# A change to a kernel

A Trainium2 kernel in raw Bass. Each change is traced through the code before it is run; then its result is given, and at the end why.

## The inputs

From the reference program:

~~~python
kernel_name = 'mk_pixart_resid_d4_seqx_r8_5d45a4'
~~~

The reference program's inputs, by name, type and shape:

~~~text
x: float32 [4, 512, 128]
cond_1024: float32 [4, 128]
ctx_1024: float32 [4, 77, 128]
mask_BxS_bf0: bool [4, 512]
mask_BxS2_bf0: bool [4, 77]
L0_xcond_q_mu: float32 [1, 1, 128]
L0_xcond_q_logsig: float32 [1, 1, 128]
L0_xcond_lnkv_g: float32 [128]
L0_xcond_lnkv_b: float32 [128]
L0_xcond_lnq_g: float32 [128]
L0_xcond_lnq_b: float32 [128]
L0_xcond_lnm_g: float32 [128]
L0_xcond_lnm_b: float32 [128]
L0_xcond_lnp_g: float32 [128]
L0_xcond_lnp_b: float32 [128]
L0_xcond_wk: float32 [128, 128]
L0_xcond_bk: float32 [128]
L0_xcond_wv: float32 [128, 128]
L0_xcond_bv: float32 [128]
L0_xcond_wq: float32 [128, 128]
L0_xcond_bq: float32 [128]
L0_xcond_wu: float32 [128, 128]
L0_xcond_bu: float32 [128]
L0_xcond_w1: float32 [128, 128]
L0_xcond_b1: float32 [128]
L0_xcond_w2: float32 [128, 128]
L0_xcond_b2: float32 [128]
L0_ffn_uzman_embeddings: float32 [8, 128]
L0_ffn_W1: float32 [8, 128, 512]
L0_ffn_b1: float32 [8, 512]
L0_ffn_W2: float32 [8, 512, 128]
L0_ffn_b2: float32 [8, 128]
L0_ffn_onbellek_durumu: float32 [8]
L1_xcond_ln1_w: float32 [128]
L1_xcond_ln1_b: float32 [128]
L1_xcond_ln2_w: float32 [128]
L1_xcond_ln2_b: float32 [128]
L1_xcond_Wq: float32 [1024, 128]
L1_xcond_Wkv: float32 [2048, 128]
L1_xcond_Wo: float32 [128, 1024]
L1_ffn_W1: float32 [8, 128, 512]
L1_ffn_W2: float32 [8, 512, 128]
L1_ffn_Wg: float32 [128, 8]
L1_ffn_bg: float32 [8]
L2_xcond_attn1_wq: float32 [128, 1024]
L2_xcond_attn1_wk: float32 [128, 1024]
L2_xcond_attn1_wv: float32 [128, 1024]
L2_xcond_attn1_wo: float32 [1024, 128]
L2_xcond_attn1_bo: float32 [128]
L2_xcond_attn2_wq: float32 [128, 1024]
L2_xcond_attn2_wk: float32 [128, 1024]
L2_xcond_attn2_wv: float32 [128, 1024]
L2_xcond_attn2_wo: float32 [1024, 128]
L2_xcond_attn2_bo: float32 [128]
L2_xcond_ff_w1: float32 [128, 1024]
L2_xcond_ff_b1: float32 [1024]
L2_xcond_ff_w2: float32 [512, 128]
L2_xcond_ff_b2: float32 [128]
L2_xcond_norm1_w: float32 [128, 256]
L2_xcond_norm1_b: float32 [256]
L2_xcond_norm2_w: float32 [128, 256]
L2_xcond_norm2_b: float32 [256]
L2_xcond_norm3_w: float32 [128, 256]
L2_xcond_norm3_b: float32 [256]
L2_ffn_gate_w: float32 [16, 128]
L2_ffn_gate_b: float32 [16]
L2_ffn_We1: float32 [16, 128, 64]
L2_ffn_be1: float32 [16, 64]
L2_ffn_We2: float32 [16, 64, 128]
L2_ffn_be2: float32 [16, 128]
L2_ffn_We3: float32 [16, 128, 64]
L2_ffn_be3: float32 [16, 64]
L2_ffn_ws1: float32 [128, 128]
L2_ffn_bs1: float32 [128]
L2_ffn_ws2: float32 [128, 128]
L2_ffn_bs2: float32 [128]
L2_ffn_ws3: float32 [128, 128]
L2_ffn_bs3: float32 [128]
L3_xcond_n1_w: float32 [6, 256, 128]
L3_xcond_n1_b: float32 [6, 256]
L3_xcond_n2_w: float32 [6, 256, 128]
L3_xcond_n2_b: float32 [6, 256]
L3_xcond_n3_w: float32 [6, 256, 128]
L3_xcond_n3_b: float32 [6, 256]
L3_xcond_qkv_w: float32 [6, 384, 128]
L3_xcond_so_w: float32 [6, 128, 128]
L3_xcond_cq_w: float32 [6, 128, 128]
L3_xcond_ck_w: float32 [6, 128, 128]
L3_xcond_cv_w: float32 [6, 128, 128]
L3_xcond_co_w: float32 [6, 128, 128]
L3_xcond_f1_w: float32 [6, 512, 128]
L3_xcond_f1_b: float32 [6, 512]
L3_xcond_f2_w: float32 [6, 128, 512]
L3_xcond_f2_b: float32 [6, 128]
L3_ffn_w_router: float32 [128]
L3_ffn_W1: float32 [128, 512]
L3_ffn_b1: float32 [512]
L3_ffn_W2: float32 [512, 128]
L3_ffn_b2: float32 [128]
~~~

## The kernel

This version passes the check below. Parts that the changes do not touch are left out, as marked.

~~~python
import numpy as np
from contextlib import ExitStack
import concourse.bass as bass
from concourse import mybir
from concourse.alu_op_type import AluOpType as ALU
F32 = mybir.dt.float32
BF = mybir.dt.bfloat16
I32 = mybir.dt.int32
U32 = mybir.dt.uint32
U8 = mybir.dt.uint8
ACT = mybir.ActivationFunctionType
AX = mybir.AxisListType.X
NB, NCTX, NL = 4, 77, 6
# ... lines 14 to 30 left out
    def __init__(self, nc, ctx, name, by=1):
        self.nc, self.ctx, self.name, self.by = nc, ctx, name, by
# ... lines 33 to 38 left out
    def __call__(self, key=None, free=()):
# ... lines 40 to 50 left out
    def at(self, key):
        return self.value(self.tab.get(key, 0))
# ... lines 53 to 55 left out
    def wait_ge(self, sem, value):
        if value > self.seen.get(sem.name, 0):
            self.e.wait_ge(sem, value)
            self.seen[sem.name] = value
class Use:
    known = False
    def __init__(self, ap, before=(), t=0.0, parts=None):
        self.ap, self.before, self.freed, self.t, self.parts = ap, before, [], t, parts
    def clear(self):
        r = []
        for u in self.before:
            if u.before:
                assert u.freed or not Use.known, "a buffer is taken whose use does not end"
                r += [s.value(n) for s, n in u.freed]
        return r
class Bufs:
    def __init__(self, aps):
        self.free = [Use(a) for a in aps]
    def ready(self, n):
        return sorted(u.t for u in self.free)[n - 1] if len(self.free) >= n else None
    def take(self):
        prev = min(self.free, key=lambda u: u.t)
        self.free.remove(prev)
        return Use(prev.ap, prev.parts or [prev])
    def give(self, u, t=0.0):
        u.t = t
        self.free.append(u)
# ... lines 83 to 86 left out
        u.parts = last
# ... lines 88 to 99 left out
        free = [k for k in range(len(self.aps)) if not self.held[k]]
# ... lines 101 to 104 left out
        u.at = (k,)
# ... lines 106 to 118 left out
        return min((t for t, _ in self.times()), default=None)
# ... lines 120 to 122 left out
        u.at = (k, k + 1)
# ... lines 124 to 137 left out
        u.at = (k,)
# ... lines 139 to 142 left out
class Want:
    def __init__(self, chain, bufs=(), after=0.0, bulk=False):
        self.chain, self.bufs, self.after, self.bulk = chain, bufs, after, bulk
        self.kind = "".join(step[0] for step in chain) + ("b" if bulk else "")
# ... lines 147 to 154 left out
        self.bias = o["bias"]
# ... lines 156 to 164 left out
    def emit(self, *step):
        self.order.append(step)
    def spawn(self, gen, owner=None):
        self.live.append([gen, None, None, owner])
# ... lines 169 to 235 left out
class Count:
    def then_inc(self, *a):
        return self
# ... lines 239 to 243 left out
    def value_load(self, *a, **k):
        return 0
def build(nc, d, out):
    ctx = ExitStack()
    with ctx:
        def sb(name, shape, dt=F32):
            return ctx.enter_context(nc.sbuf_tensor(name, shape, dt))[tuple(slice(None) for _ in shape)]
        T, A, V, G = (Sem(nc, ctx, n) for n in ("pe", "act", "dve", "pool"))
        chan = {}
        def D(name):
            if name not in chan:
                chan[name] = Sem(nc, ctx, name, 16)
            return chan[name]
# ... lines 257 to 263 left out
        RT = sb("RT", [128, 16])
# ... lines 265 to 267 left out
        EQS = sb("EQS", [128, 128])
        EN = sb("EN", [8, 132])
        ONB = sb("ONB", [128, 8])
# ... lines 271 to 273 left out
        wA = sb("wA", [128, WA_COLS])
        wB = sb("wB", [128, WB_COLS])
# ... lines 276 to 283 left out
        def view(area, cols):
            r, o = {}, 0
            for name, width in cols:
# ... lines 287 to 296 stand in the diff
            pass
# ... lines 298 to 301 left out
        slots = [[nc.dram_tensor(f"{n}{i}", (2944, 128), F32, kind="Internal").ap() for n in ("zslots", "yslots")] for i in range(2)]
# ... lines 303 to 323 left out
            c.ar = sb(n + "ar", [128, ARENA])
# ... lines 325 to 359 left out
        for c in cos:
            a, o = c.ar, [9712]
            def small(n, o=o, a=a):
                o[0] += n
# ... lines 364 to 378 stand in the diff
                r.over, r.upto = (wide[:, 64 * k:64 * k + 64].rearrange("p (a b) -> p a b", a=8) for k in range(2))
                r.past = wide[:, 0:8 * nk].rearrange("p (k e) -> p k e", k=nk)
                r.own, r.ids = own_[:, 0:nk], ids[:, 0:nk].bitcast(I32)
                r.blocks, r.ends, r.base = (share[:, 8 * k:8 * k + 8] for k in range(3))
                r.rank = rank.rearrange("p (t e) -> p t e", t=8)
# ... lines 384 to 390 stand in the diff
        for c in cos:
            e, o = Co(), [2300]
            def cut(n, o=o, a=c.ar):
# ... lines 394 to 398 left out
            e.y, e.z, e.zT, e.ring = cut4(512, 4), Bufs([cut4(512, 4)]), Bufs([cut(512)]), Bufs([cut(512)])
            e.st, e.mv, e.ve, e.rs, e.sm = cut4(24, 4), cut4(8, 4), cut(4), cut(4), cut4(768, 12)
# ... lines 401 to 406 stand in the diff
        cx = Co()
        cx.st, cx.mv = (cos[0].ar[:, o:o + 4 * k].rearrange("p (t d) -> p t d", t=4) for o, k in ((10000, 6), (10024, 2)))
        cx.ve, cx.rs = cos[0].ar[:, 10032:10036], cos[0].ar[:, 10036:10040]
# ... lines 410 to 433 left out
        for e in six:
            f, o = Co(), [4960 * (e.i // 2)]
            def own(n, o=o, a=cos[e.i % 2].ar):
# ... lines 437 to 472 left out
        def j4(ap, j, n=128):
            return ap[:, n * j:n * j + n]
        def bc4(ap):
            return ap.unsqueeze(1).to_broadcast([128, 4, ap.shape[1]])
# ... lines 477 to 484 left out
        ids = [0]
# ... lines 486 to 488 left out
        plan = Plan()
        emit, order = plan.emit, plan.order
# ... lines 491 to 505 left out
        def ln_z(c, src, t, by="V", dep=None, n=None):
# ... lines 507 to 519 left out
        first = {}
# ... lines 521 to 532 left out
        def stage0(c, b):
# ... lines 534 to 548 left out
            plan.spawn(values(), c)
            z, t = yield from ln_z(c, xb(b), 5.7, "A")
            while "eqs" not in first:
# ... lines 552 to 557 stand in the diff
                yield from do("s0base", c, ("base", k), w["bu"], chain=[("G", 1.3)], after=t)
                while b not in first:
# ... lines 560 to 629 left out
        def ahead(gates, rest, c):
# ... lines 631 to 637 left out
            plan.spawn(second(), c)
            yield from rest(c, c.i, *g)
# ... lines 640 to 646 stand in the diff
                fence("0")
                emit("load", "w2", "wB", "0")
                plan.stage("1")
# ... lines 650 to 654 left out
        def opening(c):
            yield from stage0(c, c.i)
            through(c.i)
            if c.i < 2:
                while "en" not in first:
# ... lines 660 to 666 stand in the diff
        def chain(c):
            for name, run in (("1", lambda: routed(c, "1")), ("2", lambda: both(stage2, c)),
# ... lines 669 to 678 left out
                if name not in begun:
                    begun[name] = c
# ... lines 681 to 694 stand in the diff
                        plan.spawn(init6())
                    elif name == "5":
                        emit("lay0", 1, "5")
        def attn64(c, w, q, qkey, segs, yb, tz, AO):
# ... lines 699 to 703 left out
            nk, nc_ = o, len(chunks)
# ... lines 705 to 865 left out
        def routed(c, name):
            r, n = c.route[name], uid()
            nk, nb = r.nk, (r.nk + 3) // 4
            got, slots, loaded, have = [], [], {}, {}
# ... lines 870 to 899 left out
            def shares(k, q, b, m, t):
                t = yield from do("s1h", q, m, r, n, k, chain=[("V", 1.4)], after=t)
                (u, h), t = yield Want([("T", .6), ("A", .6)], [banks, c.ring], t)
# ... lines 903 to 909 stand in the diff
            plan.spawn(gates(1, c.alt, 2 + c.i), c)
# ... lines 911 to 913 left out
            (u,), t = yield Want([("T", .6), ("V", 3.0 + .6 * r.top)], [banks], max(got))
            emit("rank", r, n, u)
            banks.give(u, t[1])
# ... lines 917 to 925 stand in the diff
                    for m in range(r.top):
# ... lines 927 to 944 left out
            def store(h, m, y, t):
# ... lines 946 to 948 left out
            for i in range(nk + 1):
                if i < nk:
# ... lines 951 to 953 left out
                    wb, zt = loaded[i][0], have[i // 4][0]
# ... lines 955 to 961 left out
                if i >= 1:
                    k = i - 1
                    h, wb, th = hs.pop(k)
                    end = k % 4 == 3 or k == nk - 1
# ... lines 966 to 989 left out
        def stage4(c, b):
# ... lines 991 to 999 left out
            zt, key, tz = yield from ln_T(c, y, c.zT, t, s, sh)
# ... lines 1001 to 1007 stand in the diff
                begun["4b"] = c
                emit("gate", ("w_w4b", "w4b"))
# ... lines 1010 to 1072 left out
        def ln6(c, t, scale, bias, by="G"):
# ... lines 1074 to 1313 left out
        plan.merge([stage6(c) for c in six] + [context6()], six)
        fence("6")
        def sync(e):
            w = Waits(e)
# ... lines 1318 to 1325 stand in the diff
                e.dma_start(CST, d["cst"]).then_inc(*D("ld_c")("c"))
                e.dma_start(wB[:, 0:d["w0"].shape[1]], d["w0"]).then_inc(*D("w_w0")("w0"))
                e.dma_start(MU8, d["mk"]).then_inc(*D("ld_m")("m"))
                e.dma_start(MROW, d["mrow"]).then_inc(*D("ld_r")("r"))
                e.dma_start(CTXT, d["ctxT"]).then_inc(*D("ld_t")("t"))
# ... lines 1331 to 1352 stand in the diff
                    w.wait_ge(*s)
                e.dma_start(x.ap[:, 0:m, :], r.ZD[512 * h:512 * h + 128 * m, :].rearrange("(k p) d -> p k d", p=128)
                            ).then_inc(*D(f"zl{r.i}_{h % 2}")(("zl", n, h)))
# ... lines 1356 to 1362 stand in the diff
                e.dma_start(lay_at[l], d["lay"][l]).then_inc(*D(f"w_l{l}")(("lay", l)))
            def lay(l, ms):
                for m in ms:
                    w.wait_ge(*T.at(("fx2", m)))
                    w.wait_ge(*G.at(("yb", m)))
                e.dma_start(lay_at[l % 2], d["lay"][l]).then_inc(*D(f"w_l{l}")(("lay", l)))
            def lay7(ms):
# ... lines 1370 to 1376 stand in the diff
                for q in (T, A, V, G):
                    w.wait_ge(*q.at(("f", "4")))
                def fill(dst, rows, n):
                    e.dma_start(dst, ON2[rows, 0:n].unsqueeze(1).to_broadcast([rows.stop - rows.start, 32, n])
                                ).then_inc(*D("mk6")("mk"))
# ... lines 1382 to 1384 left out
                for b in range(4):
                    Q = six[b].QS.rearrange("p s (t q) -> p (s t) q", t=4)
                    K = six[b].KS.rearrange("p s (t q) -> p (s t) q", t=4)
                    for p in (0, 64):
                        fill(Q[p + 54:p + 55], slice(0, 1), 128)
                        e.dma_start(six[b].KS[p + 54:p + 55, :, :], MSCR[b:b + 1, 0:512].unsqueeze(1).to_broadcast([1, 8, 512])
                                    ).then_inc(*D("mk6")("mk"))
# ... lines 1392 to 1402 left out
            def rd(ch, n, a, ncol, S, runs, sfree, R):
# ... lines 1404 to 1409 left out
            def md(c, n0, h):
# ... lines 1411 to 1414 left out
            def mw(c, n0):
# ... lines 1416 to 1419 left out
            def rq(c, n0, g):
                w.wait_ge(*A.at(("rs", n0, g)))
                e.dma_start(c.Q16, c.R[0][0:97:32, :]).then_inc(*D(f"rq{c.i}")(("rq", n0, g)))
            def rw(c, n0, g):
                w.wait_ge(*V.at(("rv", n0, g)))
                e.dma_start(c.RD, c.Q16).then_inc(*D(f"rw{c.i}")(("rw", n0, g)))
            def rb(c, n0, g):
                w.wait_ge(*D(f"rw{c.i}").at(("rw", n0, g)))
                for p in range(2):
                    for h in range(2):
                        e.dma_start(c.R[p][64 - 64 * h:128 - 64 * h, :], c.RD[2 * p + h:2 * p + h + 1, :].to_broadcast([64, 512])
                                    ).then_inc(*D(f"rb{c.i}_{p}")(("rb", n0, g + p)))
            def store(b):
# ... lines 1433 to 1442 stand in the diff
# ... lines 1443 to 1446 left out
            def pre():
# ... lines 1448 to 1522 left out
            def gate_mm(c, n, zt, key, u, rhs, nr):
                w.wait_ge(*A.at(key))
                for s in u.clear():
                    w.wait_ge(*s)
                for j in range(4):
                    i = e.matmul(u.ap[:, nr * j:nr * j + nr], j4(zt.ap, j), rhs, start=True, stop=True)
                i.then_inc(*T(("gt", n)))
            def s1g(c, m, zt, key, u, r, n, k):
                w.wait_ge(*V.at("rt"))
# ... lines 1532 to 1538 stand in the diff
                    w.wait_ge(*V.at(("C", n, k)))
# ... lines 1540 to 1542 left out
                for k in range(1, 8):
                    e.matmul(u.ap[:, 8 * k:64], W1["ones"].bitcast(BF), r.CB[:, 0:64 - 8 * k], start=False, stop=k == 7, skip_group_check=True)
                for k in range(8):
# ... lines 1546 to 1551 stand in the diff
                for j in range(m):
# ... lines 1553 to 1574 stand in the diff
                C = smv(c, 5, 4, 8)
# ... lines 1576 to 1579 left out
                    i = e.transpose(j4(u.ap, j)[0:nr, :], C[:, j, :], IDN)
# ... lines 1581 to 1586 stand in the diff
                    i = e.matmul(j4(u.ap, j), j4(h.ap, j)[0:nr, :], rows, start=True, stop=True)
                i.then_inc(*T(("br2", n), free=[h]))
            def ex1(n, zt, z, key, w1, f, b1, u, h):
# ... lines 1590 to 1592 left out
                e.matmul(u.ap, w1, z, start=True, stop=True).then_inc(*T(("ex1", n), free=[zt] if zt else []))
# ... lines 1594 to 1902 left out
            def s7r(c, n, key, zt, u, prev):
# ... lines 1904 to 1906 left out
                e.matmul(u.ap, W7["wr"], zt.ap, start=True, stop=True).then_inc(*T(("s7r", n)))
            run(dict(gate=gate, fence=fence, pre=pre, cx2=cx2, ada=ada_, lnt=lnt, s0a=s0a, s0b=s0b, s0c=s0c, s0s=s0s, s0u=s0u,
                     s0w1=s0w1, s0w2=s0w2, en=en, s1g=s1g, s3g=s3g, s5g=s5g, br1=br1, br2=br2, ex1=ex1, ex2=ex2,
                     rank=rank, zbt=zbt, re1=re1, re2=re2, s2z=s2z, endz=endz, pq=pq, pk=pk, pv=pv, mx=mx, mxc=mxc, mt=mt, sc=sc, av=av, dv=dv, wo=wo, ff1=ff1,
                     ff2=ff2, s5t=s5t, s5e=s5e, s5f=s5f, s5o=s5o, lnt6=lnt6, rp=rp, v8=v8, vc=vc, m8=m8, m8c=m8c,
                     m8t=m8t, m8w=m8w, s8=s8, a8=a8, o8=o8, t8=t8, wo8=wo8, fx1=fx1, fx2=fx2, s7r=s7r, bar=bar))
        def scalar(e):
# ... lines 1914 to 1920 stand in the diff
# ... lines 1921 to 1926 left out
            def pre2():
                w.wait_ge(*D("w_w0").at("w0"))
                e.activation(EQS, W0["qls"], ACT.Exp).then_inc(*A("eqs"))
# ... lines 1930 to 1968 left out
            def re1(r, n, k, zt, wb, u, h, end):
                w.wait_ge(*T.at(("re1", n, k)))
                for s in h.clear():
                    w.wait_ge(*s)
                if r.name == "3":
# ... lines 1974 to 1980 stand in the diff
# ... lines 1981 to 1984 left out
                else:
                    e.activation(h.ap, u.ap, f, bias=b1).then_inc(*A(("h", n), free=[u]))
# ... lines 1987 to 2021 left out
            def ff1(c, m, i, zt, z, key, u, u2, hp, h):
# ... lines 2023 to 2025 left out
            def s5g(c, n, zt, key, u):
                lg = smv(c, 1, 4, 16)
# ... lines 2028 to 2034 left out
            def s5e(c, n, i, zt, key, ct, us, h):
                b1 = W5["be1"][:, i:i + 1] if i < 8 else W5["bs1"]
# ... lines 2037 to 2096 left out
        def vector(e):
            w = Waits(e)
            xs, rcs, mss = {}, {}, {}
            def gate(k):
# ... lines 2101 to 2106 left out
            def pre():
# ... lines 2108 to 2146 left out
            def s0b(c, n, u):
                w.wait_ge(*T.at(("s0b", n)))
                e.tensor_copy(c.ar[:, 240:240 + NCTX], u.ap[:, 0:NCTX]).then_inc(*V())
# ... lines 2150 to 2157 left out
                                ).then_inc(*V(("s0vw", n), free=[u]))
# ... lines 2159 to 2165 stand in the diff
                w.wait_ge(*A.at(("z", z.n)))
                e.tensor_tensor(c.y, z.ap, bc4(W0["lpg"]), ALU.mult).then_inc(*V(free=[z]))
                w.wait_ge(*V.now())
                e.tensor_tensor(c.y, c.y, bc4(W0["lpb"]), ALU.add).then_inc(*V())
# ... lines 2170 to 2197 left out
            def s0w2(c, k, h, u):
                w.wait_ge(*T.at(("s0w2", k)))
                w.wait_ge(*G.at(("base2", k)))
                e.tensor_tensor(c.y, v4(u.ap), v4(c.ar[:, 1700:2212]), ALU.add).then_inc(*V(free=[u]))
# ... lines 2202 to 2212 left out
            def ada1():
# ... lines 2214 to 2220 stand in the diff
                w.wait_ge(*G.at("enp"))
                e.tensor_scalar(EN[:, 130:131], EN[:, 129:130], 1e-8, None, ALU.add).then_inc(*V())
                w.wait_ge(*V.now())
# ... lines 2224 to 2231 stand in the diff
                g, n = v.shape[1], v.shape[2]
# ... lines 2233 to 2269 left out
            def s1h(c, m, r, n, k):
# ... lines 2271 to 2273 left out
                w1, w2 = (r.wt[q][:, 4 * k:4 * k + 4] for q in range(2))
# ... lines 2275 to 2284 left out
            def br2(c, b, n, u, h, rows, nr):
# ... lines 2286 to 2289 left out
            def ex2(c, b, n, h, w2, acc, k, e_, C):
# ... lines 2291 to 2295 left out
                if C == "s7":
                    B2, cf = v4(c.T[:, 2, :]), c.sm[:, 5, 0:4]
                    e.tensor_tensor(B2, v4(acc.ap), bc4(W7["b2"]), ALU.add).then_inc(*V(free=[acc]))
# ... lines 2299 to 2356 left out
            def rv(c, n0, g):
                w.wait_ge(*D(f"rq{c.i}").at(("rq", n0, g)))
                e.reciprocal(c.Q16, c.Q16).then_inc(*V(("rv", n0, g)))
            def dm(c, n0, g, ao):
                w.wait_ge(*D(f"rb{c.i}_{g % 2}").at(("rb", n0, g)))
                w.wait_ge(*A.at(("ev", n0, g)))
                e.tensor_tensor(ao, ao, c.R[g % 2], ALU.mult).then_inc(*V(("dm", n0, g)))
            def wo(c, n0, g, wo_, u, yb, ao):
                w.wait_ge(*T.at(("wo", n0, g // 2)))
                w.wait_ge(*V.now())
                e.tensor_tensor(yb, yb, v4(u.ap), ALU.add).then_inc(*V(free=[u]))
# ... lines 2368 to 2378 stand in the diff
                w.wait_ge(*T.at(("rank", n)))
                e.tensor_tensor(r.over, bcE(u.ap[:, 64:72], 8), each(W1["over"], 8), ALU.is_gt).then_inc(*V())
                w.wait_ge(*V.now())
                e.tensor_reduce(r.blocks, r.over, AX, ALU.add).then_inc(*V())
                tt(r.upto, W1["upto"].rearrange("p (a b) -> p a b", a=8), each(r.blocks, 8), ALU.mult)
                w.wait_ge(*V.now())
                e.tensor_reduce(r.ends, r.upto, AX, ALU.add).then_inc(*V())
                tt(r.base, r.ends, r.blocks, ALU.subtract)
                w.wait_ge(*V.now())
                e.tensor_tensor(r.past, bcE(W1["block"][:, 0:r.nk], 8), each(r.ends, r.nk), ALU.is_ge).then_inc(*V())
                e.tensor_scalar(r.base, r.base, 128.0, None, ALU.mult).then_inc(*V())
                w.wait_ge(*V.now())
                e.tensor_reduce(r.own, r.past, AX, ALU.add).then_inc(*V())
                e.tensor_tensor(r.rank, u.ap[:, 0:64].rearrange("p (t n) -> p t n", t=8), each(r.base, 8), ALU.add).then_inc(*V(free=[u]))
                w.wait_ge(*V.now())
                e.tensor_scalar(r.ids, r.own, 7.0, None, ALU.min).then_inc(*V(("ids", n)))
                own = (r.over, r.upto)
# ... lines 2396 to 2403 left out
            def re2(r, n, k, h, wb, acc, y):
# ... lines 2405 to 2411 left out
            def ya(r, n, k):
# ... lines 2413 to 2424 left out
            def yb_(c, vec):
                w.wait_ge(*V.now())
                e.tensor_tensor(c.y, c.y, bc4(vec), ALU.add).then_inc(*V())
            def ff1(c, m, i, zt, z, key, u, u2, hp, h):
# ... lines 2429 to 2432 left out
                e.scalar_tensor_tensor(out=h, in0=u2.ap, scalar=W4F["b1"][:, i:i + 1], in1=c.T[:, i % 3, :],
                                       op0=ALU.add, op1=ALU.mult).then_inc(*V(("ffh", m, i), free=[u2]))
            def ff2(c, m, hs, hp, w2, u):
# ... lines 2436 to 2438 left out
            def sel():
                for q in (T, A, G):
                    w.wait_ge(*q.at(("f", "3")))
                e.tensor_copy(SEL.rearrange("p (e n) -> p e n", e=16), bcE(IDN[:, 0:16], 64)).then_inc(*V("sel"))
            def s5g(c, n, zt, key, u):
                lg, m1 = smv(c, 1, 4, 16), c.sm[:, 0, 0:4]
# ... lines 2445 to 2494 left out
                    e.tensor_tensor(h.ap, h.ap, us[2].ap, ALU.mult).then_inc(*V(("s5h", n, i), free=[us[2]]))
# ... lines 2496 to 2607 left out
                lnz(cx, "ctx", CT, CZ, None, NCTX)
# ... lines 2609 to 2615 stand in the diff
            w = Waits(e)
            def fence(f):
                G.mark(("f", f))
            def zs(r, n, j, m):
                w.wait_ge(*D("st_z").at("z"))
                w.wait_ge(*V.at(("pos", n)))
# ... lines 2622 to 2628 stand in the diff
            def bar(f):
                for s in (T, A, V, G):
                    w.wait_ge(*s.at(("f", f)))
            def pre():
# ... lines 2633 to 2674 left out
                e.tensor_tensor(S.ap, P0.ap if P0 else S.ap, P.ap, ALU.add).then_inc(*G(("S", n0, g), free=[P0, P] if P0 else [P]))
# ... lines 2676 to 2700 left out
                e.tensor_tensor(c.y, c.y, bc4(vec), ALU.add).then_inc(*G(("yb", m)))
            run(dict(zs=zs, yg=yg, fence=fence, pre=pre, ln=ln, cx0=cx0, pre2=pre2, lnb=lnb, s0base=s0base, en=en, s1g=s1g, sa=sa, bar=bar,
                     lng=lng, rp=rp, rps=rps, ybg=ybg))
        def run(steps):
            for name, *args in order:
                if name in steps:
                    steps[name](*args)
# ... lines 2708 to 2713 left out
        block = ctx.enter_context(nc.Block())
# ... lines 2715 to 2718 left out
        block.gpsimd(gpsimd)
CST_COLS = [("ident", 128), ("rope", 1024), ("condT", 4), ("first", 16), ("last", 8)]
# ... lines 2721 to 2728 stand in the diff
W5_COLS = [("gw", 16), ("gb", 16), ("We1", 1024), ("We3", 1024), ("We2", 1024), ("be1", 8), ("be3", 8),
           ("be2", 128), ("ws1", 128), ("ws3", 128), ("ws2", 128), ("bs1", 1), ("bs3", 1), ("bs2", 128)]
LAY_COLS = [(n, 256) for n in ("q", "k", "cq", "ck")] + [(n, 128) for n in ("v", "so", "cv", "co")] + \
# ... lines 2732 to 2738 stand in the diff
    return np.ascontiguousarray(np.broadcast_to(np.asarray(v).reshape(1, -1), (n, np.asarray(v).size)))
def _col(v):
    return np.asarray(v).reshape(-1, 128).T
def _pad(a):
    r = np.zeros((128, a.shape[1]), a.dtype)
    r[:a.shape[0]] = a
    return r
# ... lines 2746 to 2750 left out
def _pack(cols, parts):
    out = []
    for name, n in cols:
        a = np.asarray(parts[name])
        a = a.reshape(a.shape[0], -1)
        assert a.shape == (128, n), (name, a.shape, n)
        out.append(a)
    return np.ascontiguousarray(np.concatenate(out, axis=1))
def arrays_of(I):
# ... lines 2760 to 2777 left out
                                "first": _tile(np.arange(16, 0, -1, dtype=f)),
# ... lines 2779 to 2789 left out
    r["w0"] = _pack(W0_COLS, {
# ... lines 2791 to 2795 left out
        "lmb": _col(g("lnm_b")), "b1": _col(g("b1"))})
# ... lines 2797 to 2805 stand in the diff
                              "l2w": _col(g("ln2_w")), "l2b": _col(g("ln2_b"))})
    g = lambda n: I["L1_ffn_" + n]
# ... lines 2808 to 2817 stand in the diff
    r["w4a"] = _pack(W4A_COLS, at(1))
    r["w4b"] = _pack(W4A_COLS, at(2))
    r["w4f"] = _pack(W4F_COLS, {"w1": g("ff_w1"), "w2": _rows(g("ff_w2")), "b1": _col(g("ff_b1")), "b2": _tile(g("ff_b2"))})
# ... lines 2821 to 2845 left out
        "W2": _rows(g("W2")), "b2": _tile(g("b2")), "iota": _tile(np.arange(512, dtype=f)),
# ... lines 2847 to 2862 left out
~~~

## The check

Each version is built for the chip and then run in the instruction-level simulator with its race detector on. The run must end, and the outputs must be finite and agree with the reference within bounds. A version can fail by a data race, a semaphore race, a deadlock, NaN or inf, wrong values, a read of memory that it has not written, or a refusal by the build. The simulator fills memory that was never written with NaN and refuses most reads of bytes that still belong to an earlier tile.

## Change 1, to the kernel above

~~~diff
--- before.py
+++ after.py
@@ -287,10 +287,12 @@
                 r[name] = area[:, o:o + width]
                 o += width
             return r
-        W0, W1, W2 = view(wB, W0_COLS), view(wA[:, 7980:], W1_COLS), view(wB, W2_COLS)
-        W4A, W4B, W5, W7 = view(wA, W4A_COLS), view(wB, W4A_COLS), view(wA, W5_COLS), view(wB, W7_COLS)
+        W0, W1, W2 = view(wB, W0_COLS), view(wA[:, 8224:], W1_COLS), view(wB, W2_COLS)
+        W4A, W4B, W5, W7 = view(wB, W4A_COLS), view(wA, W4A_COLS), view(wB, W5_COLS), view(wA, W7_COLS)
+        W3 = view(wA[:, 8192:], W3_COLS)
+        WX = {"1": wA[:, 0:8224].rearrange("p (e n) -> p e n", e=8), "3": wA[:, 0:8192].rearrange("p (e n) -> p e n", e=8)}
         W4F = view(wA[:, 4224:], W4F_COLS)
-        lay_at = [wB[:, 0:LCOLS], wA[:, 0:LCOLS]]
+        lay_at = [wA[:, 0:LCOLS], wB[:, 0:LCOLS]]
         WL = [view(a, LAY_COLS) for a in lay_at]
         SEL = wA[:, 7200:8224]
         class Co:
@@ -364,15 +366,15 @@
                 return a[:, o[0] - n:o[0]]
             one, own_, slot, place, share = (small(n) for n in (128, 24, 16, 16, 32))
             ids, cb, wide, rank = small(24), small(32), small(184), small(64)
-            for name, top, nk, fourth in (("1", 2, 23, wA[:, 5896 + 1028 * c.i:6924 + 1028 * c.i]), ("3", 1, 15, a[:, 7432:8460])):
+            for name, top, nk in (("1", 2, 23), ("3", 1, 15)):
                 r = Co()
                 c.route[name] = r
                 r.i, r.name, r.top, r.nk = c.i, name, top, nk
                 r.Z = a[:, 0:1024].rearrange("p (t d) -> p t d", t=8)
                 r.G = [r.Z, a[:, 1024:2048].rearrange("p (t d) -> p t d", t=8)]
                 r.B = Bufs([a[:, o:o + 512].rearrange("p (k d) -> p k d", k=4) for o in (1024, 1536)])
-                r.wring = [a[:, o:o + 1028] for o in (2560, 5376, 6404)] + [fourth]
-                r.W, r.zT = Bufs(r.wring), Bufs([c.T[:, 0, :], c.T[:, 1, :]])
+                r.all, r.W = WX[name], Bufs([a[:, o:o + 516] for o in (2560, 5376, 6404, 7432)])
+                r.zT = Bufs([c.T[:, 0, :], c.T[:, 1, :]])
                 r.Y = Bufs([areas[c.i][:, 0:512], areas[c.i][:, 512:1024]])
                 r.O = [one[:, 64 * k:64 * k + 64].rearrange("p (t e) -> p t e", t=8) for k in range(2)]
                 r.CB = cb.bitcast(BF)
@@ -384,7 +386,7 @@
                 r.slot = [slot[:, 8 * k:8 * k + 8] for k in range(2)]
                 r.pos = [place[:, 8 * k:8 * k + 8].bitcast(U32) for k in range(2)]
                 r.wt = [c.sm[:, 8 + k, 0:8] for k in range(2)]
-                r.pack, r.wide = {"1": "x1", "3": "x3"}[name], {"1": 1028, "3": 1024}[name]
+                r.w2 = {"1": 516, "3": 512}[name]
                 r.f, r.table = {"1": (ACT.Gelu, "gelu"), "3": (ACT.Gelu_apprx_tanh, "tanh")}[name]
                 r.ZD, r.YD = c.ZD, c.YD
         four = list(cos)
@@ -401,6 +403,8 @@
             e.ar = cut(2300)
             four.append(e)
         c0 = cos[0]
+        W1E = view(c0.ar[:, 9200:], W1E_COLS)
+        B2 = EQS[0:8, :]
         MROW = c0.T[0:4, 2, 0:160].bitcast(U8)[:, 0:NKM]
         MROWB = c0.T[0:4, 2, 160:480].bitcast(BF)[:, 0:NKM]
         MSCR = nc.dram_tensor("mscr", (4, NKM), BF, kind="Internal").ap()
@@ -552,6 +556,9 @@
                 yield
             t = yield from do("s0d", c, z, chain=[("V", 1.4)], after=max(t, first["eqs"]))
             c.z.give(z, t)
+            first["noise"] = first.get("noise", 0) + 1
+            if first["noise"] == 4:
+                emit("w1b")
             for it in range(3):
                 k = uid()
                 zt, key, tz = yield from ln_T(c, c.y, c.zT, t, None, None, "A")
@@ -640,7 +647,7 @@
             while not got:
                 yield
             yield from rest(q, 2 + c.i, *got[0])
-        begun, done, quarter, zero, issued = {}, {}, [], set(), {"w1", "w2", "w4a", "w4f"}
+        begun, done, quarter, zero, issued = {}, {}, [], set(), {"x1", "w2"}
         def through(what):
             zero.add(what)
             if len(zero) == 5:
@@ -660,7 +667,7 @@
                     yield
                 c.work = ORDER["0"]["stagger"] + ORDER["1"]["apart"] * c.i
                 yield from chain(c)
-        PACK = {"1": "w1", "2": "w2", "3": "w1", "4": "w4a", "5": "w5"}
+        PACK = {"1": "x1", "2": "w2", "3": "x3", "4": "w4a", "5": "w5"}
         def loads(pack, area, f):
             yield from do("load", pack, area, f, chain=[("S", .4)], after=max(plan.clock[k] for k in "TAVG"))
             issued.add(pack)
@@ -681,14 +688,21 @@
                     if name != "1":
                         plan.stage(name)
                     emit("gate", ("w_" + PACK[name], PACK[name]))
+                    if name in "13":
+                        emit("gate", (f"w_w{name}", f"w{name}"))
                 c.work += ORDER[name].get("shift", 0.0) * c.i
                 yield from run()
                 done.setdefault(name, []).append(c)
                 if len(done[name]) == 2:
                     fence(name)
-                    if name == "2":
-                        plan.spawn(loads("w4b", "wB", "2"))
+                    if name == "1":
+                        emit("load", "w3", "w3", "1")
+                        plan.spawn(loads("x3", "x3", "1"))
+                    elif name == "2":
+                        plan.spawn(loads("w4a", "wB", "2"))
                     elif name == "3":
+                        plan.spawn(loads("w4b", "wA", "3"))
+                        plan.spawn(loads("w4f", "wF", "3"))
                         emit("sel")
                     elif name == "4":
                         emit("lay0", 0, "4")
@@ -903,7 +917,7 @@
                 emit("br1", q, m, u, h, 8)
                 banks.give(u, t[1])
                 (u,), t = yield Want([("T", .95), ("V", .69)], [banks], t[1])
-                emit("br2", q, b, m, u, h, W1["b2"][0:8, :], 8)
+                emit("br2", q, b, m, u, h, B2, 8)
                 banks.give(u, t[1])
                 c.ring.give(h, t[0])
                 ends.append(t[1])
@@ -917,9 +931,9 @@
             tp = t[1]
             def weights():
                 for k in range(nk):
-                    (wb,), t = yield Want([("S", .8)], [r.W], tp)
-                    emit("wl", r, n, k, wb)
-                    loaded[k] = wb, t[0] + 2.0
+                    (wb,), t = yield Want([("V", .65)], [r.W], tp)
+                    emit("wc", r, n, k, wb)
+                    loaded[k] = wb, t[0]
             def scatter():
                 t = tp
                 for j in range(8):
@@ -1001,7 +1015,7 @@
             quarter.append(c)
             if len(quarter) == 4:
                 emit("fence", "4a")
-                plan.spawn(loads("w5", "wA", "4a"))
+                plan.spawn(loads("w5", "wB", "4a"))
             while "w4b" not in issued or "w4f" not in issued:
                 yield
             if "4b" not in begun:
@@ -1318,8 +1332,14 @@
             def load(pack, area, f):
                 for s in (T, A, V, G):
                     w.wait_ge(*s.at(("f", f)))
-                o = {"wA": wA, "wB": wB, "wC": wA[:, 7168:], "wF": wA[:, 4224:]}[area]
+                if pack == "x3":
+                    e.dma_start(WX["3"], d["x3"].rearrange("e p n -> p e n")).then_inc(*D("w_x3")("x3"))
+                    return
+                o = {"wA": wA, "wB": wB, "wF": wA[:, 4224:], "w3": wA[:, 8192:]}[area]
                 e.dma_start(o[:, 0:d[pack].shape[1]], d[pack]).then_inc(*D("w_" + pack)(pack))
+            def w1b():
+                w.wait_ge(*V.at("noise"))
+                e.dma_start(B2, d["w1b"]).then_inc(*D("w_w1b")("w1b"))
             def pre():
                 e.dma_start(CT, d["ctx"]).then_inc(*D("ld_ctx")("ctx"))
                 e.dma_start(X, d["x"]).then_inc(*D("ld_x")("x"))
@@ -1331,22 +1351,14 @@
                 for lo, hi, a in AW:
                     e.dma_start(a, d["ada"][:, 128 * lo:128 * hi]).then_inc(*D("w_ada")("ada"))
                 e.dma_start(AB, d["ada"][:, 42 * 128:42 * 129]).then_inc(*D("w_ada")("ada"))
-                e.dma_start(wA[:, 7980:7980 + d["w1"].shape[1]], d["w1"]).then_inc(*D("w_w1")("w1"))
-                e.dma_start(wA[:, 0:4224], d["w4a"]).then_inc(*D("w_w4a")("w4a"))
-                e.dma_start(wA[:, 4224:5896], d["w4f"]).then_inc(*D("w_w4f")("w4f"))
+                e.dma_start(wA[:, 8224:8224 + d["w1"].shape[1]], d["w1"]).then_inc(*D("w_w1")("w1"))
+                e.dma_start(c0.ar[:, 9200:9200 + d["w1e"].shape[1]], d["w1e"]).then_inc(*D("w_w1")("w1"))
+                e.dma_start(WX["1"], d["x1"].rearrange("e p n -> p e n")).then_inc(*D("w_x1")("x1"))
                 w.wait_ge(*V.at("mrowb"))
                 e.dma_start(MSCR, MROWB).then_inc(*D("st_m")("m"))
                 for c in cos:
                     e.dma_start(c.ZD.rearrange("(k p) d -> k p d", p=128), d["none"].unsqueeze(0).to_broadcast([23, 128, 128])
                                 ).then_inc(*D("st_z")("z"))
-            def wl(r, n, k, wb):
-                w.wait_ge(*V.at(("ids", n)))
-                for s in wb.clear():
-                    w.wait_ge(*s)
-                x = e.value_load(r.ids[0:1, k:k + 1], min_val=0, max_val=7)
-                j = next(j for j, a in enumerate(r.wring) if a is wb.ap)
-                e.dma_start(wb.ap[:, 0:r.wide], d[r.pack][bass.ds(x, 1), :, :].rearrange("o p n -> (o p) n")
-                            ).then_inc(*D(f"wl{r.i}_{j}")(("wl", n, k)))
             def zl(r, n, h, m, x):
                 w.wait_ge(*D(f"zs{r.i}").at(("zs", n)))
                 for s in x.clear():
@@ -1356,7 +1368,7 @@
             def ysd(r, n, h, m, y):
                 w.wait_ge(*V.at(("ye", n, h)))
                 e.dma_start(r.YD[512 * h:512 * h + 128 * m, :].rearrange("(k p) d -> p k d", p=128),
-                            y.ap[:, 0:128 * m].rearrange("p (k d) -> p k d", k=m)).then_inc(*D(f"ys{r.i}")(("ys", n), free=[y]))
+                            y.ap[:, 0:128 * m].rearrange("p (k d) -> p k d", k=m)).then_inc(*D(f"ys{r.i}_{h % 2}")(("ys", n), free=[y]))
             def lay0(l, f):
                 for s in (T, A, V, G):
                     w.wait_ge(*s.at(("f", f)))
@@ -1370,7 +1382,7 @@
                 for m in ms:
                     w.wait_ge(*T.at(("fx2", m)))
                     w.wait_ge(*G.at(("yb", m)))
-                e.dma_start(wB[:, 0:d["w7"].shape[1]], d["w7"]).then_inc(*D("w_w7")("w7"))
+                e.dma_start(wA[:, 0:d["w7"].shape[1]], d["w7"]).then_inc(*D("w_w7")("w7"))
             def i6m():
                 w.wait_ge(*D("st_m").at("m"))
                 w.wait_ge(*V.at(("i64", 0)))
@@ -1433,10 +1445,11 @@
                 w.wait_ge(*V.at(("x7", b)))
                 o = out.rearrange("b (t p) e -> p b t e", p=128)
                 e.dma_start(o[:, b], xb(b)).then_inc(*D("st_o")("o"))
-            run(dict(load=load, pre=pre, wl=wl, zl=zl, ysd=ysd, lay0=lay0, lay=lay, lay7=lay7, i6m=i6m, rd=rd, md=md, mw=mw, rq=rq, rw=rw, rb=rb, out=store))
+            run(dict(load=load, pre=pre, zl=zl, w1b=w1b, ysd=ysd, lay0=lay0, lay=lay, lay7=lay7, i6m=i6m, rd=rd, md=md, mw=mw, rq=rq, rw=rw, rb=rb, out=store))
             w.wait_ge(*D("st_o").at("o"))
         def tensor(e):
             w = Waits(e)
+            own = {}
             def gate(k):
                 w.wait_ge(*D(k[0]).at(k[1]))
             def fence(f):
@@ -1532,7 +1545,7 @@
                 gate_mm(c, m, zt, key, u, RT, 16)
                 zt.freed.append((T, T.n))
             def s3g(c, m, zt, key, u, r, n, k):
-                gate_mm(c, m, zt, key, u, W1["wg"], 8)
+                gate_mm(c, m, zt, key, u, W3["wg"], 8)
                 zt.freed.append((T, T.n))
             def rank(r, n, u):
                 for k in range(2):
@@ -1546,6 +1559,9 @@
                     i = e.matmul(u.ap[:, 64:72], W1["ones"].bitcast(BF), r.CB[:, 8 * k:8 * k + 8], start=k == 0, stop=k == 7)
                 i.then_inc(*T(("rank", n)))
             def zbt(r, n, h, m, x, u, zt):
+                w.wait_ge(*V.at(("ids", n)))
+                for j in range(m):
+                    own[n, 4 * h + j] = e.value_load(r.ids[0:1, 4 * h + j:4 * h + j + 1], min_val=0, max_val=7)
                 w.wait_ge(*D(f"zl{r.i}_{h % 2}").at(("zl", n, h)))
                 for s in u.clear():
                     w.wait_ge(*s)
@@ -1553,22 +1569,22 @@
                     i = e.transpose(j4(u.ap, j), x.ap[:, j, :], IDN)
                 i.then_inc(*T(("zbt", n, h), free=[x]))
             def re1(r, n, k, zt, wb, u, h, end):
-                j = next(j for j, a in enumerate(r.wring) if a is wb.ap)
                 w.wait_ge(*A.at(("zb", n, k // 4)))
-                w.wait_ge(*D(f"wl{r.i}_{j}").at(("wl", n, k)))
+                w.wait_ge(*V.at(("wc", n, k)))
                 for s in u.clear():
                     w.wait_ge(*s)
                 for j in range(4):
                     i = e.matmul(j4(u.ap, j), j4(wb.ap, j), j4(zt.ap, k % 4), start=True, stop=True)
-                i.then_inc(*T(("re1", n, k), free=[zt] if end else []))
+                i.then_inc(*T(("re1", n, k), free=[zt, wb] if end else [wb]))
             def re2(r, n, k, h, wb, acc, y):
                 w.wait_ge(*A.at(("re1", n, k)))
                 if k % 4 == 0:
                     for s in acc.clear():
                         w.wait_ge(*s)
                 for j in range(4):
-                    i = e.matmul(j4(acc.ap, k % 4), j4(h.ap, j), j4(wb.ap, 4 + j), start=j == 0, stop=j == 3)
-                i.then_inc(*T(("re2", n, k), free=[h, wb]))
+                    w2 = r.all[:, bass.ds(own[n, k], 1), r.w2 + 128 * j:r.w2 + 128 * j + 128].rearrange("p e n -> p (e n)")
+                    i = e.matmul(j4(acc.ap, k % 4), j4(h.ap, j), w2, start=j == 0, stop=j == 3)
+                i.then_inc(*T(("re2", n, k), free=[h]))
             def s5g(c, n, zt, key, u):
                 gate_mm(c, n, zt, key, u, W5["gw"], 16)
             def br1(c, n, u, h, nr):
@@ -1581,6 +1597,7 @@
                 i.then_inc(*T(("br1", n)))
             def br2(c, b, n, u, h, rows, nr):
                 w.wait_ge(*A.at(("br1", n)))
+                w.wait_ge(*D("w_w1b").at("w1b"))
                 for s in u.clear():
                     w.wait_ge(*s)
                 for j in range(4):
@@ -1914,7 +1931,7 @@
             w = Waits(e)
             def gate(k):
                 w.wait_ge(*D(k[0]).at(k[1]))
-                if k[0] != "w_w1":
+                if k[0] not in ("w_x1", "w_w1"):
                     w.wait_ge(*V.at("ada"))
             def fence(f):
                 A.mark(("f", f))
@@ -1974,7 +1991,7 @@
                     e.activation(h.ap, u.ap, r.f).then_inc(*A(("re1", n, k), free=[u]))
                     return
                 for j in range(4):
-                    i = e.activation(j4(h.ap, j), j4(u.ap, j), r.f, bias=wb.ap[:, 1024 + j:1025 + j])
+                    i = e.activation(j4(h.ap, j), j4(u.ap, j), r.f, bias=wb.ap[:, 512 + j:513 + j])
                 i.then_inc(*A(("re1", n, k), free=[u, wb]))
             def ex1(n, zt, z, key, w1, f, b1, u, h):
                 w.wait_ge(*T.at(("ex1", n)))
@@ -2159,7 +2176,7 @@
             def s0d(c, z):
                 w.wait_ge(*A.at(("z", z.n)))
                 w.wait_ge(*A.at("eqs"))
-                e.tensor_tensor(c.y, z.ap, bc4(EQS), ALU.mult).then_inc(*V(free=[z]))
+                e.tensor_tensor(c.y, z.ap, bc4(EQS), ALU.mult).then_inc(*V("noise", free=[z]))
                 w.wait_ge(*V.now())
                 e.tensor_tensor(c.y, c.y, bc4(W0["qmu"]), ALU.add).then_inc(*V())
             def s0p(c, z):
@@ -2214,7 +2231,7 @@
                 w.wait_ge(*V.now())
                 e.tensor_scalar(ADA[:, 0:21, :], ADA[:, 0:21, :], 1.0, None, ALU.add).then_inc(*V("ada"))
             def en(u):
-                E = W1["E"][0:8, :]
+                E = W1E["E"][0:8, :]
                 w.wait_ge(*D("w_w1").at("w1"))
                 e.scalar_tensor_tensor(out=EN[:, 0:128], in0=E, scalar=1.0, in1=E, op0=ALU.mult, op1=ALU.mult,
                                        accum_out=EN[:, 128:129]).then_inc(*V("en0"))
@@ -2224,8 +2241,8 @@
                 e.reciprocal(EN[:, 131:132], EN[:, 130:131]).then_inc(*V())
                 w.wait_ge(*V.now())
                 e.tensor_scalar(EN[:, 0:128], E, EN[:, 131:132], None, ALU.mult).then_inc(*V("en"))
-                e.tensor_scalar(ONB, W1["onb"], 0.1, None, ALU.mult).then_inc(*V())
-                e.tensor_copy(RT[:, 0:8], W1["ET"]).then_inc(*V())
+                e.tensor_scalar(ONB, W1E["onb"], 0.1, None, ALU.mult).then_inc(*V())
+                e.tensor_copy(RT[:, 0:8], W1E["ET"]).then_inc(*V())
                 w.wait_ge(*T.at("en"))
                 e.tensor_copy(RT[:, 8:16], u.ap[:, 0:8]).then_inc(*V("rt", free=[u]))
             def first_max(v, oh, mx_, m2, prio):
@@ -2368,11 +2385,17 @@
             def s3g(c, m, zt, key, u, r, n, k):
                 lg, C = smv(c, 2, 4, 8), r.O[0][:, 4 * k:4 * k + 4, :]
                 w.wait_ge(*T.at(("gt", m)))
-                e.tensor_tensor(lg, u.ap[:, 0:32].rearrange("p (t n) -> p t n", t=4), bc4(W1["bg"]), ALU.add
+                e.tensor_tensor(lg, u.ap[:, 0:32].rearrange("p (t n) -> p t n", t=4), bc4(W3["bg"]), ALU.add
                                 ).then_inc(*V(free=[u]))
                 first_max(lg, C, c.sm[:, 0, 24:28], c.sm[:, 0, 28:32], cc["first"][:, 8:16])
                 w.wait_ge(*V.now())
                 e.tensor_copy(r.CB[:, 32 * k:32 * k + 32].rearrange("p (t n) -> p t n", t=4), C).then_inc(*V(("C", n, k)))
+            def wc(r, n, k, wb):
+                w.wait_ge(*V.at(("ids", n)))
+                for s in wb.clear():
+                    w.wait_ge(*s)
+                x = e.value_load(r.ids[0:1, k:k + 1], min_val=0, max_val=7)
+                e.tensor_copy(wb.ap[:, 0:r.w2], r.all[:, bass.ds(x, 1), 0:r.w2].rearrange("p e n -> p (e n)")).then_inc(*V(("wc", n, k)))
             def rank(r, n, u):
                 def each(v, k):
                     return v.unsqueeze(1).to_broadcast([128, k, v.shape[1]])
@@ -2609,7 +2632,7 @@
             run(dict(gate=gate, fence=fence, bar=bar, pre=pre, pre3=pre3, pre4=pre4, cx0=cx0, cx1=cx1, ln=ln, lnz=lnz, s0a=s0a,
                      s0b=s0b, s0c=s0c, s0d=s0d, s0p=s0p, s0s=s0s, s0u=s0u, s0w2=s0w2, xadd=xadd, ada=ada_, ada1=ada1,
                      en=en, s1g=s1g, s1h=s1h, br2=br2, ex2=ex2, i64=i64, s2z=s2z, mx=mx, mxc=mxc, ms=ms, rv=rv, dm=dm,
-                     wo=wo, s3g=s3g, rank=rank, re2=re2, ya=ya, yb=yb_, ff1=ff1, ff2=ff2, sel=sel, s5g=s5g, s5h=s5h, s5e=s5e, s5o=s5o, mk6=mk6,
+                     wo=wo, s3g=s3g, wc=wc, rank=rank, re2=re2, ya=ya, yb=yb_, ff1=ff1, ff2=ff2, sel=sel, s5g=s5g, s5h=s5h, s5e=s5e, s5o=s5o, mk6=mk6,
                      rp=rp, m8=m8, m8c=m8c, m8t=m8t, m8w=m8w, o8=o8, wo8=wo8, fx2=fx2,
                      s7r=s7r, s7c=s7c, s7w=s7w))
         def gpsimd(e):
@@ -2622,7 +2645,8 @@
                 e.indirect_dma_start(out=r.ZD, out_offset=bass.IndirectOffsetOnAxis(ap=r.pos[m][:, j:j + 1], axis=0), in_=r.Z[:, j, :],
                                      in_offset=None).then_inc(*D(f"zs{r.i}")(("zs", n)))
             def yg(r, n, j, m):
-                w.wait_ge(*D(f"ys{r.i}").at(("ys", n)))
+                for q in range(2):
+                    w.wait_ge(*D(f"ys{r.i}_{q}").at(("ys", n)))
                 e.indirect_dma_start(out=r.G[m][:, j, :], out_offset=None, in_=r.YD,
                                      in_offset=bass.IndirectOffsetOnAxis(ap=r.pos[m][:, j:j + 1], axis=0)
                                      ).then_inc(*D(f"yg{r.i}_{j // 4}")(("yg", n, j // 4)))
@@ -2721,8 +2745,9 @@
 ADA_COLS = [("w", 42 * 128), ("b", 42)]
 W0_COLS = [(n, 128) for n in ("wk", "wv", "wqT", "wu", "w1", "w2", "bu", "b2", "lpg", "lpb", "qmu", "qls")] + \
     [("cond", 512)] + [(n, 1) for n in ("kvg", "kvb", "bk", "bv", "lqg", "lqb", "bq", "lmg", "lmb", "b1")]
-W1_COLS = [("ET", 8), ("E", 128), ("b2", 128), ("onb", 8), ("wg", 8), ("bg", 8), ("over", 8), ("upto", 64), ("block", 23),
-           ("before", 64), ("ones", 64)]
+W1_COLS = [("over", 8), ("upto", 64), ("block", 23), ("before", 64), ("ones", 64)]
+W1E_COLS = [("ET", 8), ("E", 128), ("onb", 8)]
+W3_COLS = [("wg", 8), ("bg", 8)]
 W2_COLS = [("wq", 1024), ("wk", 1024), ("wv", 1024), ("wo", 1024), ("l1w", 1), ("l1b", 1), ("l2w", 1), ("l2b", 1)]
 W4A_COLS = [("wq", 1024), ("wk", 1024), ("wv", 1024), ("wo", 1024), ("bo", 128)]
 W4F_COLS = [("w1", 1024), ("w2", 512), ("b1", 8), ("b2", 128)]
@@ -2732,7 +2757,7 @@
     [("f1", 512), ("f2", 512), ("f1b", 4), ("f2b", 128)]
 W7_COLS = [("wr", 128), ("W1", 512), ("b1", 4), ("W2", 512), ("b2", 128), ("iota", 512), ("idx", 4)]
 LCOLS = sum(n for _, n in LAY_COLS)
-WA_COLS = 7980 + sum(n for _, n in W1_COLS)
+WA_COLS = 8224 + sum(n for _, n in W1_COLS)
 WB_COLS = max(sum(n for _, n in c) for c in (W0_COLS, W2_COLS, W4A_COLS, W5_COLS))
 ARENA = 10900
 def _tile(v, n=128):
@@ -2797,9 +2822,10 @@
     exp1 = lambda w: w.transpose(1, 0, 2).reshape(128, -1)
     g = lambda n: I["L0_ffn_" + n]
     E = g("uzman_embeddings")
-    parts = {"ET": E.T, "E": _pad(E), "b2": _pad(g("b2")), "onb": _tile(g("onbellek_durumu"))}
+    r["w1e"] = _pack(W1E_COLS, {"ET": E.T, "E": _pad(E), "onb": _tile(g("onbellek_durumu"))})
+    r["w1b"] = np.ascontiguousarray(g("b2"))
     inner = lambda w: w.reshape(8, 4, 128, 128).transpose(0, 2, 1, 3).reshape(8, 128, 512)
-    r["x1"] = np.ascontiguousarray(np.concatenate([g("W1"), inner(g("W2")), g("b1").reshape(8, 4, 128).transpose(0, 2, 1)], axis=2))
+    r["x1"] = np.ascontiguousarray(np.concatenate([g("W1"), g("b1").reshape(8, 4, 128).transpose(0, 2, 1), inner(g("W2"))], axis=2))
     g = lambda n: I["L1_xcond_" + n]
     r["w2"] = _pack(W2_COLS, {"wq": g("Wq").T, "wk": g("Wkv")[:1024].T, "wv": g("Wkv")[1024:].T,
                               "wo": _crossed(g("Wo").T), "l1w": _col(g("ln1_w")), "l1b": _col(g("ln1_b")),
@@ -2808,10 +2834,10 @@
     r["x3"] = np.ascontiguousarray(np.concatenate([g("W1"), inner(g("W2"))], axis=2))
     r["none"] = np.zeros((128, 128), f)
     halves = lambda a: np.ascontiguousarray((a.astype(f).view(np.uint32) >> 16).astype(np.uint16)).view(f)
-    parts.update({"wg": g("Wg"), "bg": _tile(g("bg")), "over": _tile(128.0 * np.arange(8, dtype=f)),
+    r["w3"] = _pack(W3_COLS, {"wg": g("Wg"), "bg": _tile(g("bg"))})
+    r["w1"] = _pack(W1_COLS, {"over": _tile(128.0 * np.arange(8, dtype=f)),
                   "upto": _tile(np.tril(np.ones((8, 8), f))), "block": _tile(np.arange(23, dtype=f)),
                   "before": halves(np.triu(np.ones((128, 128), f), 1)), "ones": halves(np.ones((128, 128), f))})
-    r["w1"] = _pack(W1_COLS, parts)
     g = lambda n: I["L2_xcond_" + n]
     at = lambda k: {"wq": g(f"attn{k}_wq"), "wk": g(f"attn{k}_wk"), "wv": g(f"attn{k}_wv"),
                     "wo": _crossed(g(f"attn{k}_wo")), "bo": _tile(g(f"attn{k}_bo"))}
~~~

### Trace

1. The hunks in order.
   - Views: W1 moves to `wA[:, 8224:]`. `WX["1"]` is wA 0:8224 as 8×1028, `WX["3"]` is wA 0:8192, and W3 is wA 8192:8208. W4A/W4B, W5, W7 and `lay_at` swap sides.
   - Routes: the ring becomes four 516-column slots at 2560, 5376, 6404 and 7432 of each arena. `r.all` and `r.w2` are added; `wring`, `fourth`, `pack` and `wide` go.
   - W1E sits at `c0.ar[:, 9200:]`; `B2 = EQS[0:8, :]`.
   - Planner: `w1b` after the fourth `s0d`; `issued`, `PACK`, gates and loads change; `br2` takes B2; `wl` on sync becomes `wc` on vector.
   - Sync: `load`, `w1b`, `pre`; `ys` semaphores are split by `h % 2`; w7 goes to wA.
   - Tensor: register loads in `zbt`, new waits in `re1`, a dynamic operand in `re2`, a wait in `br2`.
   - Scalar: the gate test and the bias column. Vector: "noise", W1E, W3, `wc`. Pool: `yg` waits on two semaphores. Host: packing.

2. Widths. W1 is 8+64+23+64+64 = 223, so `WA_COLS` = 8447. Formerly it was 7980+511 = 8491, so wA shrinks. wB is still max(2058, 4100, 4224, 3778) = 4224. `LCOLS` is 1024+512+512+512+4+128 = 2692 and W7 is 1800, so each fits either side. W1E takes 9200:9344, below the small buffers that start at 9712. No growth.

3. Packing against columns. x1 is now W1 512, b1 4, W2 512. `wc` copies `0:r.w2`, which is 516; the bias is read at `512 + j`, and `re2` reads from `516 + 128j`, ending at 1028. For "3", `r.w2` = 512 and the last read ends at 1024. Each matches its row length, and `wb` is 516 wide. The offsets agree.

4. Do the wA tenants overlap in time? x1 is loaded in `pre` and gated by `emit("gate", ("w_" + PACK[name], PACK[name]))`. w3 writes 8192:8208, the tail of expert 7 in x1, and x3 writes 0:8192. Both loads wait `s.at(("f", f))` with f = "1" on T, A, V and G, emitted after both chains finish stage 1. W1 at 8224 survives into stage 3, where `rank` still needs it. w4b (0:4224) and w4f (4224:5896) wait for fence "3", as does `sel` (7200:8224) on T, A and G; T's `re1` had waited for `wc`, the vector reader of x3. lay 0 goes to wA after "4" and ends at 2692, clear of SEL. For these tenants, closed by the fences.

5. wB: W0, then W2 after "0", w4a after "2", w5 after "4a", lay 1 after "5". Stage 4's first attention reads W4A from wB and w5 comes after `emit("fence", "4a")`. w7 replaces layer 4's area; 4 % 2 = 0 is wA, which agrees with the new W7. The start-of-stage test on `issued` is left out; `loads` adds x3, w4a, w4b, w4f and w5 to that set.

6. EQS as b2. Readers are the four `s0d`, each marked "noise"; `w1b` waits `V.at("noise")`, and the key is re-marked by each call. Could it stand for the first only? `Sem.__call__` is left out, but "ada" and "mk" are marked many times and waited as totals, so the last value is the one used. The vector engine had waited for `A.at("eqs")`, so the scalar write is ordered too. `br2` waits `D("w_w1b")`. Can that wait block T before the fourth `s0d`? `s0d` precedes the three iterations of stage 0, whereas `br2` follows a whole stage 0 and a gate. Stage 1 of a chain can start while others are in stage 0, so the order is a matter of the planner's times. The printed lines favour `w1b` first, but do not prove it.

7. W1E. Two DMAs mark `("w1")` on `w_w1`, so the wait is for 32. `en` takes that wait before reading `W1E["E"]`, and ONB and RT follow on the same engine. Whether the ADA areas `AW` or the Co at 2300 reach 9200 is in left-out lines. wA 5896:7980 and the slot at 7432 during stage 1 have the same uncertainty; those lines cannot settle it.

8. The ring, by hand, stage 1, nk = 23. k = 0..3: slots are first taken, `clear` gives no waits, and `wc` waits "ids". Ids need `rank` on T, hence the gates of both images of that arena, so the stage 0 data of these two images there has been consumed. k = 4: `wb.clear()` waits for what freed k = 0: T's `re1` (`[wb]`, or `[zt, wb]` at the end of a four) and scalar's `re1` (`free=[u, wb]`), the bias reader. `re2` no longer reads `wb`, so its removal from the free list is right. k = 22 follows the same rule. In stage 3 scalar does not read `wb`, and T's entry is sufficient.

9. Reads of the slot: `re1` on T waits `V.at(("wc", n, k))`; scalar waits T's `re1`, so the copy is visible to both. T's `re2` reads `r.all` directly, covered by its own x1 or x3 gate.

10. Register values. `zbt` waits `V.at(("ids", n))`, then loads `own[n, 4h + j]` for j < m. For h = 5, m = 3 gives 20..22; `re2` k = 22 finds its key. `zbt` for k // 4 precedes `re1`, hence `re2`, so no key is missing. In the counting pass `value_load` returns 0 and slices still form. The ids buffer is shared by "1" and "3"; stage 3 writes it after a T wait in `rank`, later in T's order than the loads. The range 0..7 keeps `ds(x, 1)` inside eight experts.

11. Legality. `tensor_copy` is SBUF to SBUF, fp32, partitions from dim 0 only; the expert index is a step of 1028 or 1024 elements along the partition, within the 16-bit step the Trainium skill's SBUF page describes. The dynamic operand in `re2` is the moving one, 128 columns. Whether tensor's register load is accepted is not stated; sync already made 2·23 + 2·15 = 76 such loads. Live values on T are a few groups of four per chain.

12. `wc` neighbours on vector: it waits on ids by semaphore, so the register load sees finished data. Its waits refer to steps planned earlier (the slot is given back before the next `Want`), so the in-order engines form no cycle here.

13. `ys` split: h runs 0..5 or 0..3, so both parities exist and both hold key `("ys", n)`; `yg` waits both totals. The Y slot's free entry carries the semaphore of its own DMA. The removed `wl` took its `wl{i}_{j}` increments with it, and their only printed reader, `re1`, was rewritten.

14. Weighing. The riskiest access is `wc` overwriting a slot still in use, closed by `free=[zt, wb] if end else [wb]` with scalar's `free=[u, wb]`. Next are the x1 and W1E placements beside unseen tenants, and the `br2` wait. No printed line yields a fault; the forecast is a pass with moderate doubt.

Verdict before the run: it passes the check (chance of passing: 66 in 100).

### Result

The version passed the check.

## Why change 1 passed

A near version failed with a semaphore race:

~~~text
SemaphoreRace: DVE (I-31727) waits for semaphore $125 s_ys10 >= 48, which can be met by SP (I-116) (incremented it to 48) and also by SP (I-118) (incremented it to 64): on hardware the wait may pass after either.
~~~

From that version to this one:

~~~diff
--- before.py
+++ after.py
@@ -1369,5 +1369,5 @@
                 w.wait_ge(*V.at(("ye", n, h)))
                 e.dma_start(r.YD[512 * h:512 * h + 128 * m, :].rearrange("(k p) d -> p k d", p=128),
-                            y.ap[:, 0:128 * m].rearrange("p (k d) -> p k d", k=m)).then_inc(*D(f"ys{r.i}")(("ys", n), free=[y]))
+                            y.ap[:, 0:128 * m].rearrange("p (k d) -> p k d", k=m)).then_inc(*D(f"ys{r.i}_{h % 2}")(("ys", n), free=[y]))
             def lay0(l, f):
                 for s in (T, A, V, G):
@@ -1383,5 +1383,5 @@
                     w.wait_ge(*T.at(("fx2", m)))
                     w.wait_ge(*G.at(("yb", m)))
-                e.dma_start(wB[:, 0:d["w7"].shape[1]], d["w7"]).then_inc(*D("w_w7")("w7"))
+                e.dma_start(wA[:, 0:d["w7"].shape[1]], d["w7"]).then_inc(*D("w_w7")("w7"))
             def i6m():
                 w.wait_ge(*D("st_m").at("m"))
@@ -2646,5 +2646,6 @@
                                      in_offset=None).then_inc(*D(f"zs{r.i}")(("zs", n)))
             def yg(r, n, j, m):
-                w.wait_ge(*D(f"ys{r.i}").at(("ys", n)))
+                for q in range(2):
+                    w.wait_ge(*D(f"ys{r.i}_{q}").at(("ys", n)))
                 e.indirect_dma_start(out=r.G[m][:, j, :], out_offset=None, in_=r.YD,
                                      in_offset=bass.IndirectOffsetOnAxis(ap=r.pos[m][:, j:j + 1], axis=0)
~~~

The place most likely to break was the Y store semaphore.

In the near version every `ysd` of one arena's route marked `D(f"ys{r.i}")`. `r.Y` has two slots, so two stores can be in flight, each adding 16. The message names a DVE wait for 48 that SP I-116 (to 48) and SP I-118 (to 64) can both meet. Likely it is the reuse wait for a Y slot, carried by `free=[y]`; the lines that take it are left out.

The rule comes from the message and from the Trainium skill's DMA page: two DMAs in flight sharing one semaphore can let a wait that counts only the earlier one pass before its data has landed, unless the later increments are ordered after that wait or after the increments it counts; a semaphore for each in-flight slot avoids this.

`D(f"ys{r.i}_{h % 2}")` gives alternate stores separate semaphores. Store h + 2 waits `V.at(("ye", n, h))` for its own h. If the slots alternate, that result needed the slot of store h, whose completion DVE had already awaited. `yg` then waits for both semaphores. The other differing line sends w7 to wA, where `W7` is viewed; the message does not concern it.

The kernel before the change had the single `ys{r.i}` and passed. Likely `wl`'s DMAs, which SP issued between stores and T's `re1` waited for, showed the earlier stores complete; the change removes them. The decisive order there is left out.

The trace in hindsight. The forecast was right. Step 13 came nearest: it said the slot's entry "carries the semaphore of its own DMA", but never asked whether two stores in flight could meet one wait, nor what removing `wl` did to SP's queue.

Step 2 is false at "3778": `W5_COLS` sums to 32 + 3072 + 16 + 128 + 384 + 2 + 128 = 3762. The maximum stays 4224.

Steps 6, 7 and 8 rested partly on left-out lines: the planner's times, the `AW` areas and stage 0's tenants. The pass settles, for the simulator, the `br2` wait and the W1E and x1 placement, and step 11's doubt about tensor's register loads. The chip was not run.

To carry over. When a change removes work from a queue that also issues DMAs, recheck each DMA semaphore shared by buffers in flight: where a wait counts only the earlier store, and the waiting engine does not already know that store complete, the next store's increments must be ordered after that wait, or after the increments that it counts, or go to another semaphore.
